# A change to a kernel

A Trainium2 kernel in raw Bass. Each change is traced through the code before it is run; then its result is given, and at the end why.

## The inputs

From the reference program:

~~~python
kernel_name = 'mk_decoder_preln_d1_seqx_r2_47ac77'
~~~

The reference program's inputs, by name, type and shape:

~~~text
x: float32 [16, 224, 512]
ctx_1024: float32 [16, 750, 512]
mask_1x1xSxS2_fk1: float32 [1, 1, 224, 750]
L0_attn_norm_w: float32 [512]
L0_attn_W_in: float32 [512, 2048]
L0_attn_conv_w: float32 [1024, 4]
L0_attn_conv_b: float32 [1024]
L0_attn_W_x: float32 [1024, 96]
L0_attn_W_dt: float32 [64, 1024]
L0_attn_b_dt: float32 [1024]
L0_attn_A_log: float32 [1024, 16]
L0_attn_D: float32 [1024]
L0_attn_W_out: float32 [1024, 512]
L0_xattn_Wq: float32 [512, 512]
L0_xattn_bq: float32 [512]
L0_xattn_Wk: float32 [512, 512]
L0_xattn_bk: float32 [512]
L0_xattn_Wv: float32 [512, 512]
L0_xattn_bv: float32 [512]
L0_xattn_Wo: float32 [512, 512]
L0_xattn_bo: float32 [512]
L0_ffn_w1: float32 [2048, 512]
L0_ffn_b1: float32 [2048]
L0_ffn_w2: float32 [512, 2048]
L0_ffn_b2: float32 [512]
~~~

## The kernel

This version passes the check below. Parts that the changes do not touch are left out, as marked.

~~~python
from contextlib import ExitStack
import numpy as np
import concourse.bass as bass
from concourse import mybir
P = 128
F32 = mybir.dt.float32
F32R = mybir.dt.float32r
ALU = mybir.AluOpType
ACT = mybir.ActivationFunctionType
AX_X = mybir.AxisListType.X
BANK = 512
EPS = 1e-5
# ... lines 13 to 53 left out
class Early:
    def __init__(self, mem, L, D, DI, R, N, KEYS, F, KC=125):
        TT, KD, M, FT = L // 2, D // P, DI // P, F // P
# ... lines 57 to 75 left out
        for name, shape, at, dtype in (
            ("x_0", [P, 4, D], place["keys0"], F32), ("x_1", [P, 4, D], place["hT"], F32),
            ("x_2", [P, 4, D], place["hT"] + 4 * row, F32), ("rows", [P, 4, D], place["v0"], F32),
            ("rowsT_hi", [P, KD, 4 * P], place["wq"], F32R), ("rowsT_lo", [P, KD, 4 * P], place["xt0"], F32R),
            *((f"{name}_w2_{i}", [P, D], at, dtype) for name, dtype in (("raw", F32), ("sign", F32R))
              for i, at in enumerate((place["keys0"] + 4 * row, place["v0"] + 4 * row, place["v0"] + 5 * row))),
# ... lines 82 to 94 left out
def mamba_phase(nc, t, x1_dram, bc_dram, du_dram, k_dram, v_dram, wsum, ident, shared, early):
    B, L, D = t["x"].shape
# ... lines 97 to 99 left out
    M = DI // P
# ... lines 101 to 110 left out
    SLOTS = G4 * M
# ... lines 112 to 118 left out
    KC = 125
    CHUNKS = t["ctxT"].shape[2] // KC
# ... lines 121 to 123 left out
    UNITS = 2 * CHUNKS
    OUTS = len(shared.kv_out)
    LAST = M - 2
# ... lines 127 to 130 left out
    with ExitStack() as stack:
# ... lines 132 to 166 left out
        S = mem.semaphores(
# ... lines 168 to 172 left out
            "tap", "conv", "z", "xs", "zs", "xd_ps", "xd", "bc", "dt_ps", "log_part", "square", "part",
# ... lines 174 to 180 left out
        ALL = B * SLOTS
        slots = range(-68, ALL + 50)
# ... lines 183 to 219 left out
        for n, slot in enumerate(kv_slot):
# ... lines 221 to 224 left out
        bank_of = {}
# ... lines 226 to 235 left out
        def pair_of_tiles(name, b, pair):
            return work[:, bank_of[name, b, pair], 0:2 * L].rearrange("p (j l) -> p j l", j=2)
        def tensor_program():
            freed = [None] * BANKS
            turn = [0]
            def take_bank(unit, sem, value):
                bank = bank_of[unit] = turn[0] % BANKS
                turn[0] += 1
                if freed[bank] is not None:
                    pe.wait_ge(*freed[bank])
                freed[bank] = (S[sem], value)
                return bank
# ... lines 248 to 257 left out
            def transpose_h(b):
                pe.wait_ge(S["h"], 2 * (b + 1))
                for half in range(2):
                    bank = take_bank(("hT", b, half), "hT", 2 * b + half + 1)
# ... lines 262 to 267 left out
            def project(b, name, pair):
# ... lines 269 to 271 left out
                bank = take_bank((name, b, pair), "z" if name == "z" else "conv", PAIRS * b + pair + 1)
# ... lines 273 to 278 left out
            def x_dbl(b):
                bank = take_bank(("xd", b, 0), "bc", b + 1)
# ... lines 281 to 285 left out
            def dt_raw(b, pair):
                bank = take_bank(("dt", b, pair), "part", PAIRS * b + pair + 1)
# ... lines 288 to 293 left out
            def out_proj(b, i):
                bank = take_bank(("o", b, i), "sum", 2 * b + i + 1)
# ... lines 296 to 298 left out
                for m in range(M):
                    if b == B - 1 and m == LAST:
# ... lines 301 to 312 left out
            def project_kv(n):
                chunk, side, half = n // 4, n % 2, n % 4 // 2
                bank = take_bank(("kv", n), "kv", n + 1)
# ... lines 316 to 331 left out
            for slot in slots:
# ... lines 333 to 344 left out
                for b in range(B):
                    if slot - b * SLOTS in O_SLOTS:
                        out_proj(b, O_SLOTS.index(slot - b * SLOTS))
# ... lines 348 to 351 left out
        def scalar_program():
# ... lines 353 to 383 left out
            def keep_hT(b):
                if b:
                    act.wait_ge(S["z_ps"], PAIRS * b)
                for half in range(2):
                    act.wait_ge(S["hT_ps"], 2 * b + half + 1)
                    for j in range(2):
                        k = 2 * half + j
                        e = act.activation(hT[:, k, :], work[:, bank_of["hT", b, half], j * L:(j + 1) * L],
                                           ACT.Copy, scale=norm_w[:, k:k + 1])
                    e.then_inc(S["hT"], 1)
            def keep_kv(n):
                out, bank = kv_out[n % OUTS], bank_of["kv", n]
# ... lines 396 to 406 left out
            def last_tap(b, pair):
                bank = bank_of["x", b, pair]
# ... lines 409 to 416 left out
            def keep_z(b, pair):
                bank = bank_of["z", b, pair]
# ... lines 419 to 436 left out
            def keep_xd(b):
                bank = bank_of["xd", b, 0]
# ... lines 439 to 457 left out
            def softplus_log(b, pair):
                n = PAIRS * b + pair
                cols = slice(2 * pair, 2 * pair + 2)
                act.wait_ge(S["part"], n + 1)
# ... lines 462 to 473 left out
            def wait_for_room():
                for name, value in (("xd_ps", B), ("dt_ps", PAIRS * B), ("hT_ps", 2 * B), ("z_ps", PAIRS * B), ("dt", B),
                                    ("u", B), ("part", PAIRS * B), ("gated", B - 1), ("du_out", 16 * B),
# ... lines 477 to 508 left out
            for slot in slots:
# ... lines 510 to 551 left out
        def vector_program():
# ... lines 553 to 563 left out
            def older_taps(b, pair):
                bank = bank_of["x", b, pair]
# ... lines 566 to 577 left out
            def softplus_series(b, pair):
# ... lines 579 to 584 left out
                dve.scalar_tensor_tensor(
                    out=dt[:, cols, :], in0=series, scalar=LOG1P_SMALL * (LOG1P_SMALL ** 2 / 3 - LOG1P_SMALL / 2 + 1),
                    in1=dt[:, cols, :], op0=ALU.min, op1=ALU.add).then_inc(S["part"], 1)
# ... lines 588 to 609 left out
            def add_residual(b, i):
                bank = bank_of["o", b, i]
# ... lines 612 to 640 left out
            for slot in slots:
# ... lines 642 to 658 left out
                for b in range(B):
                    at = slot - b * SLOTS
                    if at - 3 in O_SLOTS:
                        add_residual(b, O_SLOTS.index(at - 3))
# ... lines 663 to 665 left out
        def gpsimd_program():
# ... lines 667 to 700 left out
            def softplus_sum(b):
                pool.wait_ge(S["part"], PAIRS * (b + 1))
# ... lines 703 to 726 left out
            for slot in range(slots[0], ALL + 50):
# ... lines 728 to 742 left out
                if slot == ALL - 1:
                    gate_last(slice(0, LAST), PAIRS - 1)
                if slot == ALL + 4:
                    gate_last(slice(LAST, M), PAIRS)
                    rsqrt_of_next()
        def sync_program():
# ... lines 749 to 796 left out
            def load_ctx(chunk):
                if chunk >= 2:
                    sp.wait_ge(S["kv_ps"], 4 * (chunk - 1))
                b, first = chunk // (CHUNKS // 2), chunk % (CHUNKS // 2) * WIDE
# ... lines 801 to 815 left out
            for slot in slots:
# ... lines 817 to 831 left out
                for n in kept_at.get(slot - 1, ()):
                    store_kv(n)
                    if n % 4 == 3 and n // 4 + 2 < CHUNKS // 2 * B:
# ... lines 835 to 856 left out
def attention_phase(nc, t, x1_dram, x2_dram, k_dram, v_dram, mv_dram, mv2, row_mv, wsum, ident, shared, early, sps):
    B, D, KEYS = t["ctxT"].shape
# ... lines 859 to 861 left out
    HEADS = 16
    DH = D // HEADS
    GROUP = P // DH
    GROUPS = HEADS // GROUP
    SLOTS = HEADS
    KC = 125
    CHUNKS = KEYS // KC
    HALF = KEYS // 2
    PAIRS = CHUNKS // 2
    SCALE = float(DH) ** -0.5
    N_ALL = B * SLOTS
    assert KC * CHUNKS == KEYS and CHUNKS % 2 == 0 and 2 * L <= BANK
    pe, act, dve, pool, sp = nc.tensor, nc.scalar, nc.vector, nc.gpsimd, nc.sync
    with ExitStack() as stack:
        mem = Memory(nc, stack, "b_")
        wq, wo, bq, mask, ln, hT = (early[name] for name in ("wq", "wo", "bq", "mask", "ln", "hT"))
        bv = mem.sbuf("bv", [P, KD])
        bv_wide = mem.sbuf("bv_wide", [P, KD, TT])
        bo = mem.sbuf("bo", [P, D])
        stats1, mv1, var_eps, guess, tmp, rstd = (early[n] for n in ("stats", "mv", "var_eps", "guess", "tmp", "rstd"))
        keys = [early["keys0"], mem.sbuf("keys1", [P, GROUPS, KEYS])]
        q32 = [mem.sbuf(f"q32_{i}", [P, L]) for i in range(2)]
        v = [early["v0"], mem.sbuf("v1", [KC, CHUNKS, D])]
        xt = [early["xt0"], mem.sbuf("xt1", [TT, 2, D])]
        stats = mem.sbuf("stats", [TT, 2, 6])
        sc = [mem.sbuf(f"sc{i}", [TT, GROUP, KEYS]) for i in range(2)]
        half_min = mem.sbuf("half_min", [TT, 2, GROUP])
        nmax = mem.sbuf("nmax", [TT, 2, GROUP])
        esum = mem.sbuf("esum", [TT, 2, HEADS])
        rsum = mem.sbuf("rsum", [TT, 2, GROUP])
        rwide = mem.sbuf("rwide", [TT, 2, GROUP, DH])
        pT = [mem.sbuf(f"pT{i}", [KC, 2, GROUP * CHUNKS, TT]) for i in range(2)]
        rb = mem.sbuf("rb", [P, L])
        oT = [mem.sbuf(f"oT{i}", [P, GROUPS, L]) for i in range(2)]
        x2_var, x2_guess, x2_tmp = (mem.sbuf(name, [TT, 2]) for name in ("x2_var", "x2_guess", "x2_tmp"))
        alpha2 = mem.sbuf("alpha2", [P, KD])
        diag = mem.sbuf("diag", [P, KD, P])
        ones = mem.sbuf("ones", [P, P])
        last_w2 = mem.arena("last_w2", [P, D])
        raw_w2 = [*(early[f"raw_w2_{i}"] for i in range(3)), mem.inside("raw_w2_3", [P, D], last_w2)]
        s2 = [*(early[f"sign_w2_{i}"] for i in range(3)), mem.inside("sign_w2_3", [P, D], last_w2, F32R)]
        alpha1, alpha2_row, b1, b2 = (early[name] for name in ("alpha1", "alpha2_row", "b1", "b2"))
        rows_in, rows, rowsT = early["x_0"], early["rows"], (early["rowsT_hi"], early["rowsT_lo"])
        F = t["w1"].shape[0]
# ... lines 906 to 912 stand in the diff
            "bv_in", "bo_in", "w1_in", "k0", "k1",
            "xin0", "xin1", "xout0", "xout1", "stats1", "row_var", "row_log", "row_guess", "rstd",
            "ln", "res", "unit", "hT", "q32", "v0", "v1", "bv", "bo",
            "s_ps", "ttr", "nmax", "exp", "t_ps", "pt_act", "pt_dve",
# ... lines 917 to 923 stand in the diff
        def pairs_of(tile):
            return tile // PAIRS, tile % PAIRS
        def place(m, pair):
            first = m % 2 * 2 * CHUNKS + 4 * pair
            return pT[m // GROUP % 2][:, m // 2 % 2, first:first + 4, :]
        def transposed(tile):
            return tps[0:KC, tile % 2, 0:4 * TT].rearrange("p (c l) -> p c l", c=4)
        def tensor_program():
            freed = [None, None]
            count = [0]
            def take_bank(unit, sem, value):
                bank = bank_of[unit] = count[0] % 2
                count[0] += 1
                if freed[bank] is not None:
                    pe.wait_ge(*freed[bank])
                freed[bank] = (S[sem], value)
                return bank
            def signal(unit, instruction):
                unit_of[unit] = unit_of.get("last", 0) + 1
                unit_of["last"] = unit_of[unit]
                instruction.then_inc(S["unit"], 1)
            def transpose_h(b, part):
                bank = take_bank(("hT", b, part), "hT", 2 * (b - 1) + part + 1)
                pe.wait_ge(S["ln"], b)
                for k2 in range(2):
                    for i in range(2):
                        mm = pe.transpose(ups[:, bank, k2 * L + i * TT:k2 * L + (i + 1) * TT],
                                          ln[:, i, (2 * part + k2) * P:(2 * part + k2 + 1) * P], ident[0:TT, 0:TT])
                signal(("hT", b, part), mm)
            def value_bias():
                bank = take_bank("bv", "bo", 1)
                pe.wait_ge(S["bv"], 1)
                for k in range(KD):
                    mm = pe.matmul(ups[0:TT, bank, :], bv_wide[:, k, :], wo[:, k, :],
                                   start=(k == 0), stop=(k == KD - 1))
                signal("bv", mm)
            def project_q(b, g):
                G = b * GROUPS + g
                bank = take_bank(("q", G, 0), "q32", G + 1)
                if b:
                    pe.wait_ge(S["hT"], 2 * b)
                for k in range(KD):
                    mm = pe.matmul(ups[:, bank, 0:L], wq[:, k, g * P:(g + 1) * P], hT[:, k, :],
                                   start=(k == 0), stop=(k == KD - 1))
                signal(("q", G, 0), mm)
            def scores(n):
                G, i, half = n // GROUP, n // 2 % 2, n % 2
                b, g = G // GROUPS, G % GROUPS
                if b:
                    pe.wait_ge(S[f"k{b % 2}"], 16 * loads(b))
                pe.wait_ge(S["q32"], G + 1)
                if n:
                    pe.wait_ge(S["ttr"], GROUP * n)
                for j in range(GROUP):
                    rows = slice(j * DH, (j + 1) * DH)
                    mm = pe.matmul(sps[0:TT, j, 0:HALF], q32[G % 2][rows, i * TT:(i + 1) * TT],
                                   keys[b % 2][rows, g, half * HALF:(half + 1) * HALF], start=True, stop=True)
                mm.then_inc(S["s_ps"], 1)
            def transpose_p(m, pair):
                tile = m * PAIRS + pair
                pe.wait_ge(S["exp"], 2 * m + (1 if pair == 0 else 2))
                if tile >= 2:
                    n, before = pairs_of(tile - 2)
                    if before == 1:
                        pe.wait_ge(S["pt_dve"], n + 1)
                    else:
                        pe.wait_ge(S["pt_act"], 2 * n + before // 2 + 1)
                for c in range(4):
                    head, chunk = divmod(4 * pair + c, CHUNKS)
                    mm = pe.transpose(tps[0:KC, tile % 2, c * TT:(c + 1) * TT],
                                      sc[m // 2 % 2][:, 2 * (m % 2) + head, chunk * KC:(chunk + 1) * KC],
                                      ident[0:TT, 0:TT])
                mm.then_inc(S["t_ps"], 1)
            def spread_sums(G):
                bank = take_bank(("r", G, 0), "rb", G + 1)
                pe.wait_ge(S["rwide"], G + 1)
                for i in range(2):
# ... lines 1001 to 1019 stand in the diff
                for g in range(GROUPS):
                    mm = pe.matmul(ups[0:TT, bank, :], oT[b % 2][:, g, i * TT:(i + 1) * TT], wo[:, g, :],
                                   start=(g == 0), stop=(g == GROUPS - 1))
                signal(("o", b, i), mm)
            def spread_alpha():
                bank = take_bank("alpha", "alpha2_row", 1)
                pe.wait_ge(S["const"], KD + 1)
                for k in range(KD):
                    mm = pe.matmul(ups[:, bank, k * P:(k + 1) * P], ones[:], diag[:, k, :], start=True, stop=True)
                signal("alpha", mm)
            def transpose_rows(k):
                bank = take_bank(("rows", k), "rows_lo", k + 1)
                pe.wait_ge(S["rows"], 1)
                for i in range(4):
                    mm = pe.transpose(ups[:, bank, i * P:(i + 1) * P], rows[:, i, k * P:(k + 1) * P], ident[:])
                signal(("rows", k), mm)
            def hidden(f):
                pe.wait_ge(S["s1"], KD)
                pe.wait_ge(S["rows_lo"], KD)
                pe.wait_ge(S["ttr"], GROUP * N_ALL)
                for k in range(KD):
                    for part in range(2):
                        mm = pe.matmul(sps[:, f, 0:T], shared.s1[:, k, f * P:(f + 1) * P], rowsT[part][:, k, :],
                                       start=(k == 0 and part == 0), stop=(k == KD - 1 and part == 1))
                mm.then_inc(S["f_ps"], 1)
            for slot in slots:
                before = 2 <= slot <= N_ALL + 1
                if slot == 3:
                    value_bias()
                if slot == 8:
# ... lines 1050 to 1078 stand in the diff
                hidden(f)
            pe.wait_ge(S["f_ps"], 3)
        def scalar_program():
            def keep_hT(b, part):
                act.wait_ge(S["unit"], unit_of["hT", b, part])
                act.wait_ge(S["unit"], unit_of["q", b * GROUPS - 1, 0])
                act.activation(hT[:, 2 * part:2 * part + 2, :],
                               ups[:, bank_of["hT", b, part], 0:2 * L].rearrange("p (k l) -> p k l", k=2),
                               ACT.Copy).then_inc(S["hT"], 1)
            def guess_rsqrt(b):
                act.wait_ge(S["row_var"], b)
                act.activation(guess[:], var_eps[:], ACT.Ln).then_inc(S["row_log"], 1)
                act.wait_ge(S["row_log"], b)
                act.activation(guess[:], guess[:], ACT.Exp, scale=-0.5).then_inc(S["row_guess"], 1)
            def keep_q(G):
                g = G % GROUPS
                act.wait_ge(S["unit"], unit_of["q", G, 0])
                if G >= 2:
                    act.wait_ge(S["s_ps"], GROUP * (G - 1))
                act.activation(q32[G % 2][:], ups[:, bank_of["q", G, 0], 0:L], ACT.Identity, bias=bq[:, g:g + 1],
                               scale=SCALE).then_inc(S["q32"], 1)
            def exponential(n):
                block, j = n // GROUP, n % GROUP
                G = block // 2
                head = G % GROUPS * GROUP + j
                act.wait_ge(S["nmax"], block + 1)
                if G >= GROUPS:
                    act.wait_ge(S["rwide"], G - GROUPS + 1)
                act.activation(sc[block % 2][:, j, :], sc[block % 2][:, j, :], ACT.Exp, scale=-1.0,
                               bias=nmax[:, block % 2, j:j + 1],
                               accum_out=esum[:, block % 2, head:head + 1]).then_inc(S["exp"], 1)
            def keep_pT(m, pair):
                tile = m * PAIRS + pair
                act.wait_ge(S["t_ps"], tile + 1)
                if m >= 2 * GROUP:
                    act.wait_ge(S["pv"], m // GROUP - 1)
                act.activation(place(m, pair), transposed(tile), ACT.Copy).then_inc(S["pt_act"], 1)
            def keep_sums(G):
                act.wait_ge(S["unit"], unit_of["r", G, 0])
                if G:
                    act.wait_ge(S["oT"], G)
                act.activation(rb[:], ups[:, bank_of["r", G, 0], 0:L], ACT.Copy).then_inc(S["rb"], 1)
            def sign_w1(k):
                act.wait_ge(S["w1_in"], 16)
                act.activation(shared.s1[:, k, :], shared.raw_1[:, k, :], ACT.Sign).then_inc(S["s1"], 1)
            def sign_w2(i):
                act.wait_ge(S["w2_in"], 16 * 4)
                act.activation(s2[i][:], raw_w2[i][:], ACT.Sign).then_inc(S["w2"], 1)
            def guess_rsqrt_x2(b):
                act.wait_ge(S["x2_var"], b + 1)
                act.activation(x2_guess[:], x2_var[:], ACT.Ln).then_inc(S["x2_log"], 1)
                act.wait_ge(S["x2_log"], b + 1)
                act.activation(x2_guess[:], x2_guess[:], ACT.Exp, scale=-0.5).then_inc(S["x2_guess"], 1)
            def keep_rows(k):
                act.wait_ge(S["unit"], unit_of["rows", k])
                act.wait_ge(S["unit"], unit_of["q", B * GROUPS - 1, 0])
                act.activation(rowsT[0][:, k, :], ups[:, bank_of["rows", k], :], ACT.Copy).then_inc(S["rows_hi"], 1)
            for slot in slots:
                before = 2 <= slot <= N_ALL + 1
                if slot - 3 * SLOTS in range(KD):
                    sign_w1(slot - 3 * SLOTS)
# ... lines 1140 to 1170 stand in the diff
        def vector_program(steps):
            def stats_of_x1(b):
                dve.wait_ge(S[f"xin{b % 2}"], 16 * loads(b))
                for i in range(2):
                    steps.after(dve.bn_stats(stats1[:, i, :], xt[b % 2][:, i, :]))
                steps.settle()
                if b >= 2:
                    dve.wait_ge(S["ln"], b - 1)
                    dve.wait_ge(S["row_var"], b - 1)
                for i in range(2):
                    e = dve.bn_aggr(mv1[:, i, :], stats1[:, i, :])
                e.then_inc(S["stats1"], 1)
            def normalise(b):
                dve.wait_ge(S["stats1"], b)
                dve.wait_ge(S["rstd"], b)
                if b >= 2:
                    dve.wait_ge(S["unit"], unit_of["hT", b - 1, 1])
                for i in range(2):
                    e = dve.tensor_scalar(ln[:, i, :], xt[b % 2][:, i, :], mv1[:, i, 0:1], rstd[:, i:i + 1],
                                          ALU.subtract, ALU.mult)
                e.then_inc(S["ln"], 1)
            def widen_bv():
                dve.wait_ge(S["bv_in"], 16)
                dve.tensor_copy(bv_wide[:], bv[:].unsqueeze(2).broadcast_to([P, KD, TT])).then_inc(S["bv"], 1)
            def fold_bv():
                dve.wait_ge(S["unit"], unit_of["bv"])
                dve.wait_ge(S["bo_in"], 16)
                dve.tensor_tensor(bo[0:TT, :], bo[0:TT, :], ups[0:TT, bank_of["bv"], :], ALU.add).then_inc(S["bo"], 1)
            def negate_and_mask(n):
                block, half = n // 2, n % 2
                cols = slice(half * HALF, (half + 1) * HALF)
                dve.wait_ge(S["s_ps"], n + 1)
                if half == 0 and block:
                    dve.wait_ge(S["nmax"], block)
                if half == 0 and block >= 2:
                    dve.wait_ge(S["t_ps"], 2 * PAIRS * (block - 1))
                for j in range(GROUP):
                    dve.tensor_tensor_reduce(
                        out=sc[block % 2][:, j, cols], in0=sps[0:TT, j, 0:HALF], in1=mask[:, block % 2, cols],
                        scale=-1.0, scalar=3.0e38, op0=ALU.add, op1=ALU.min,
                        accum_out=half_min[:, half, j:j + 1]).then_inc(S["ttr"], 1)
                if half:
                    dve.wait_ge(S["ttr"], GROUP * (n + 1))
                    dve.tensor_tensor(nmax[:, block % 2, :], half_min[:, 0, :], half_min[:, 1, :],
                                      ALU.min).then_inc(S["nmax"], 1)
            def keep_pT(m):
                tile = m * PAIRS + 1
                dve.wait_ge(S["t_ps"], tile + 1)
                if m >= 2 * GROUP:
                    dve.wait_ge(S["pv"], m // GROUP - 1)
                dve.tensor_copy(place(m, 1), transposed(tile)).then_inc(S["pt_dve"], 1)
            def invert_sums(b, g):
                G = b * GROUPS + g
                dve.wait_ge(S["exp"], 2 * GROUP * (G + 1))
                if G:
                    dve.wait_ge(S["unit"], unit_of["r", G - 1, 0])
                steps.after(dve.reciprocal(rsum[:], esum[:, :, g * GROUP:(g + 1) * GROUP]))
                steps.settle()
                for i in range(2):
                    e = dve.tensor_copy(rwide[:, i], rsum[:, i, :].unsqueeze(2).broadcast_to([TT, GROUP, DH]))
                e.then_inc(S["rwide"], 1)
            def scale_o(b, g):
                G = b * GROUPS + g
                dve.wait_ge(S["pv"], G + 1)
                dve.wait_ge(S["rb"], G + 1)
                if b >= 2:
                    dve.wait_ge(S["unit"], unit_of["o", b - 2, 1])
                dve.tensor_tensor(oT[b % 2][:, g, :], ups[:, bank_of["pv", G, 0], 0:L], rb[:],
                                  ALU.mult).then_inc(S["oT"], 1)
            def add_residual(b, i):
                dve.wait_ge(S["unit"], unit_of["o", b, i])
                dve.wait_ge(S["res"], b + 1)
                dve.tensor_tensor(xt[b % 2][:, i, :], xt[b % 2][:, i, :], ups[0:TT, bank_of["o", b, i], :],
# ... lines 1244 to 1251 left out
                dve.wait_ge(S["x2_read"], b + 1)
                for i in range(2):
                    e = dve.bn_aggr(mv2[:, 2 * b + i, :], stats[:, i, :])
                e.then_inc(S["stats"], 1)
            def scales():
                dve.tensor_scalar(alpha1[:], wsum[:, 0:FT], 1.0 / D, None, ALU.mult)
                dve.tensor_reduce(alpha2[:], wsum[:, FT:].rearrange("p (r c) -> p r c", c=F // D), AX_X,
                                  ALU.add).then_inc(S["alpha2"], 1)
                dve.wait_ge(S["alpha2"], 1)
                for k in range(KD):
                    dve.tensor_scalar(diag[:, k, :], ident[:], alpha2[:, k:k + 1], 1.0 / F, ALU.mult,
                                      ALU.mult).then_inc(S["const"], 1)
                dve.memset(ones[:], 1.0).then_inc(S["const"], 1)
            def keep_alpha():
                dve.wait_ge(S["unit"], unit_of["alpha"])
                dve.tensor_copy(alpha2_row[:], ups[:, bank_of["alpha"], 0:D]).then_inc(S["alpha2_row"], 1)
            def normalise_rows():
                dve.wait_ge(S["rows_in"], 16)
                dve.wait_ge(S["mv_in0"], 16)
                dve.wait_ge(S["pv"], GROUPS * (B - 1))
                for i in range(4):
                    e = dve.tensor_scalar(rows[:, i, :], rows_in[:, i, :], row_mv[:, i, 0:1], row_mv[:, i, 1:2],
                                          ALU.subtract, ALU.mult)
                e.then_inc(S["rows"], 1)
            def split_rows(k):
                dve.wait_ge(S["rows_hi"], k + 1)
                dve.wait_ge(S["unit"], unit_of["hT", B - 1, 1])
                dve.wait_ge(S["xout0"], 16 * (B // 2))
                dve.tensor_tensor(rowsT[1][:, k, :], ups[:, bank_of["rows", k], :], rowsT[0][:, k, :].bitcast(F32),
                                  ALU.subtract).then_inc(S["rows_lo"], 1)
            for slot in slots:
                before = 2 <= slot <= N_ALL + 1
                if slot == 2:
                    widen_bv()
                if slot == 6:
                    scales()
                if slot == 9:
                    keep_alpha()
                if slot == 5:
# ... lines 1291 to 1309 stand in the diff
                for b in range(B):
# ... lines 1311 to 1319 stand in the diff
        def gpsimd_program():
            steps = Steps(pool, S["pool_step"])
            def rsqrt_of_rows(b):
                pool.wait_ge(S["stats1"], b)
                if b >= 2:
                    pool.wait_ge(S["row_guess"], b - 1)
                pool.tensor_scalar(var_eps[:], mv1[:, :, 1], EPS, None, ALU.add).then_inc(S["row_var"], 1)
                pool.wait_ge(S["row_guess"], b)
                pool.wait_ge(S["row_var"], b)
                if b >= 2:
                    pool.wait_ge(S["ln"], b - 1)
                newton_rsqrt(steps, rstd[:], guess[:], var_eps[:], tmp[:]).then_inc(S["rstd"], 1)
            def rsqrt_of_x2(b):
                pool.wait_ge(S["stats"], b + 1)
                if b:
                    pool.wait_ge(S["x2_guess"], b)
                pool.tensor_scalar(x2_var[:], mv2[:, 2 * b:2 * b + 2, 1], EPS, None, ALU.add).then_inc(S["x2_var"], 1)
                pool.wait_ge(S["x2_guess"], b + 1)
                pool.wait_ge(S["x2_var"], b + 1)
                newton_rsqrt(steps, mv2[:, 2 * b:2 * b + 2, 1], x2_guess[:], x2_var[:], x2_tmp[:]).then_inc(S["x2_rstd"], 1)
            def add_bo(b):
                if b:
                    pool.wait_ge(S["ln"], b)
                else:
                    pool.wait_ge(S["bo"], 1)
                for i in range(2):
                    e = pool.tensor_tensor(xt[b % 2][:, i, :], xt[b % 2][:, i, :], bo[0:TT, :], ALU.add)
                e.then_inc(S["res"], 1)
# ... lines 1348 to 1358 stand in the diff
                if b >= 2:
                    sp.wait_ge(S[f"xout{b % 2}"], 16 * (b // 2))
                    sp.wait_ge(S["x2_read"], b - 1)
                sp.dma_start(xt[b % 2][:], x1_dram[b].rearrange("(i p) d -> p i d", p=TT)).then_inc(S[f"xin{b % 2}"], 16)
            def load_k(b):
                if b >= 2:
                    sp.wait_ge(S["s_ps"], SLOTS * (b - 1))
                sp.dma_start(keys[b % 2][:], k_dram[b]).then_inc(S[f"k{b % 2}"], 16)
            def store_x2(b):
                sp.wait_ge(S["x2"], 2 * (b + 1))
                sp.dma_start(x2_dram[b].rearrange("(i p) d -> p i d", p=TT), xt[b % 2][:]).then_inc(S[f"xout{b % 2}"], 16)
            def store_stats(b):
                sp.wait_ge(S["x2_rstd"], b + 1)
                sp.dma_start(mv_dram[b].rearrange("(i p) c -> p i c", p=TT),
                             mv2[:, 2 * b:2 * b + 2, :]).then_inc(S["stats_out"], 16)
            def load_v(b):
                if b >= 2:
                    sp.wait_ge(S["pv"], GROUPS * (b - 1))
                sp.dma_start(v[b % 2][:], v_dram[b].rearrange("(c p) d -> p c d", p=KC)).then_inc(S[f"v{b % 2}"], 16)
            def load_w1():
                sp.dma_start(shared.raw_1[:], t["w1T"].rearrange("(k p) f -> p k f", p=P)).then_inc(S["w1_in"], 16)
            def load_mv(first, last, sem):
                sp.wait_ge(S["stats_out"], 16 * -(-last * P // L))
                sp.dma_start(row_mv[:, first:last, :],
                             mv_dram.rearrange("b l c -> (b l) c").rearrange("(n p) c -> p n c", p=P)[:, first:last, :]
                             ).then_inc(S[sem], 16)
            def load_rows():
                sp.wait_ge(S["s_ps"], SLOTS * (B - 1))
                sp.dma_start(rows_in[:], x2_dram.rearrange("b l d -> (b l) d").rearrange("(n p) d -> p n d", p=P)[:, 0:4, :]
                             ).then_inc(S["rows_in"], 16)
            def load_w2():
                sp.wait_ge(S["pv"], GROUPS * (B - 1))
                for i in range(4):
                    sp.dma_start(raw_w2[i][:], t["w2T"][i * P:(i + 1) * P, :]).then_inc(S["w2_in"], 16)
            ready = (B - 1) * L // P
            for slot in slots:
                if slot == 2 * SLOTS:
                    load_w1()
                if slot == LAST - SLOTS:
                    load_mv(0, 4, "mv_in0")
# ... lines 1399 to 1416 stand in the diff
            for b in range(B - 2, B):
                sp.wait_ge(S[f"xout{b % 2}"], 16 * (b // 2 + 1))
            sp.wait_ge(S["biases"], 16 * 2)
        act.dma_start(bv[:], t["bv"]).then_inc(S["bv_in"], 16)
        act.dma_start(bo[:], t["bo"].partition_broadcast(P)).then_inc(S["bo_in"], 16)
        for dst, src in ((b1[:], t["b1"]), (b2[:], t["b2"].partition_broadcast(P))):
            act.dma_start(dst, src).then_inc(S["biases"], 16)
        tensor_program()
        scalar_program()
        vector_program(Steps(dve, S["dve_step"]))
        gpsimd_program()
        sync_program()
        mem.end()
        return s2
def ffn_phase(nc, t, x2_dram, mv_dram, out, row_mv, ident, shared, early, first_s2, sps):
    B, L, D = x2_dram.shape
    TILES = 4
    T = TILES * P
    STEPS = B * L // T
    KD = D // P
    F = t["w1"].shape[0]
    FT = F // P
    LAG = 2
    assert T <= BANK and D <= BANK and B * L % T == 0
    pe, act, dve, pool, sp = nc.tensor, nc.scalar, nc.vector, nc.gpsimd, nc.sync
    with ExitStack() as stack:
        mem = Memory(nc, stack, "c_")
        s1 = shared.s1
        QUARTER = F // D
        b1, b2, alpha1, alpha2_row = (early[name] for name in ("b1", "b2", "alpha1", "alpha2_row"))
        places = [mem.arena(f"w2_{a}", [P, QUARTER, D]) for a in range(1, KD)]
        w2 = [mem.inside(f"raw_w2_{a}", [P, QUARTER, D], place) for a, place in enumerate(places, 1)]
        signs = [mem.inside(f"sign_w2_{a}", [P, QUARTER, D], place, F32R) for a, place in enumerate(places, 1)]
        s2 = [*(tile[:] for tile in first_s2), *(tile[:, i, :] for tile in signs for i in range(QUARTER))]
        xt = [early[f"x_{i}"] for i in range(3)]
        ln = early["rows"]
        hT = [[early["rowsT_hi"], early["rowsT_lo"]], [mem.sbuf(f"hT1_{n}", [P, KD, T], F32R) for n in ("hi", "lo")]]
        g32 = [mem.sbuf(f"g32_{i}", [P, T]) for i in range(2)]
# ... lines 1455 to 1458 left out
        S = mem.semaphores(
            *(f"w2_{a}" for a in range(1, KD)), "xin0", "xin1", "xin2", "xout0", "xout1", "xout2", "mv_in", "sign", "ln", "res", "h_ps", "h_hi", "h_lo", "f_ps", "gelu", "g_hi", "g_lo", "o_ps", "o_tile", "prod", "sum")
# ... lines 1461 to 1463 left out
        slots = range(STEPS * FT + LAG + 1)
        ALL = STEPS * FT
        MADE = 3
        ready = (B - 1) * L // P
        def tensor_program():
# ... lines 1469 to 1475 left out
            def hidden(n):
# ... lines 1477 to 1481 left out
                for k in range(KD):
                    for part in range(2):
                        mm = pe.matmul(fps[:, n % 3, 0:T], s1[:, k, f * P:(f + 1) * P], hT[c % 2][part][:, k, :],
                                       start=(k == 0 and part == 0), stop=(k == KD - 1 and part == 1))
                mm.then_inc(S["f_ps"], 1)
            def second(n):
# ... lines 1488 to 1491 left out
                for i in range(TILES):
                    if f == 0 and c:
                        pe.wait_ge(S["prod"], TILES * (c - 1) + i + 1)
                    for part in range(2):
                        mm = pe.matmul(ops[:, i, :], gT[n % (LAG + 1)][part][:, i * P:(i + 1) * P], s2[f],
                                       start=(f == 0 and part == 0), stop=(f == FT - 1 and part == 1))
# ... lines 1498 to 1501 left out
            for slot in slots:
# ... lines 1503 to 1510 left out
        def loads(c):
            return c // 3 + (c % 3 > 0)
# ... lines 1513 to 1518 left out
        def scalar_program():
# ... lines 1520 to 1535 left out
            for slot in slots:
# ... lines 1537 to 1544 left out
        def vector_program():
            def normalise(c):
                dve.wait_ge(S[f"xin{c % 3}"], 16 * loads(c))
# ... lines 1548 to 1573 left out
            for slot in slots:
# ... lines 1575 to 1584 left out
        def gpsimd_program():
# ... lines 1586 to 1602 left out
            for slot in slots:
# ... lines 1604 to 1611 left out
        def sync_program():
# ... lines 1613 to 1616 left out
            def load_mv():
                sp.dma_start(row_mv[:, ready:, :], mv_dram.rearrange("b l c -> (b l) c").rearrange("(n p) c -> p n c", p=P)
                             [:, ready:, :]).then_inc(S["mv_in"], 16)
# ... lines 1620 to 1625 left out
            for slot in slots:
# ... lines 1627 to 1640 left out
    B, L, D = t["x"].shape
# ... lines 1642 to 1689 left out
~~~

## The check

Each version is built for the chip and then run in the instruction-level simulator with its race detector on. The run must end, and the outputs must be finite and agree with the reference within bounds. A version can fail by a data race, a semaphore race, a deadlock, NaN or inf, wrong values, a read of memory that it has not written, or a refusal by the build. The simulator fills memory that was never written with NaN and refuses most reads of bytes that still belong to an earlier tile.

## Change 1, to the kernel above

~~~diff
--- before.py
+++ after.py
@@ -906,7 +906,8 @@
         FT = F // P
         T = 4 * P
         LAST = (B - 1) * SLOTS
-        ROWS_AT = (LAST + 13, LAST + 15, LAST + 16, LAST + 17)
+        ROWS_AT = (LAST + 12, LAST + 13, LAST + 16, LAST + 17)
+        Q_AT = (-2, 1, 5, 9)
         tps = mem.psum("tps", [P, 2, BANK])
         ups = mem.psum("ups", [P, 2, BANK])
         S = mem.semaphores(
@@ -917,7 +918,7 @@
             "rwide", "rb", "pv", "oT", "x2", "x2_read", "stats", "stats_out", "dve_step", "pool_step",
             "x2_var", "x2_log", "x2_guess", "x2_rstd", "biases", "const", "alpha2", "alpha2_row", "s1", "mv_in0", "mv_in1",
             "rows_in", "w2_in", "w2", "rows", "rows_hi", "rows_lo", "f_ps")
-        slots = range(-6, B * SLOTS + SLOTS // 2 + 2)
+        slots = range(-6, B * SLOTS + SLOTS // 2 + 5)
         unit_of, bank_of = {}, {}
         def loads(b):
             return b // 2 + b % 2
@@ -1001,19 +1002,22 @@
                     mm = pe.matmul(ups[:, bank, i * TT:(i + 1) * TT], rwide[:, i].rearrange("p j d -> p (j d)"),
                                    ident[0:TT, 0:TT], start=True, stop=True)
                 signal(("r", G, 0), mm)
-            def weigh_v(b, g):
+            def weigh_v(b, g, part):
                 G = b * GROUPS + g
-                bank = take_bank(("pv", G, 0), "oT", G + 1)
-                pe.wait_ge(S["pt_act"], 2 * GROUP * (G + 1))
-                pe.wait_ge(S["pt_dve"], GROUP * (G + 1))
-                if b:
-                    pe.wait_ge(S[f"v{b % 2}"], 16 * loads(b))
-                for c in range(CHUNKS):
+                if part == 0:
+                    take_bank(("pv", G, 0), "oT", G + 1)
+                    pe.wait_ge(S["pt_act"], 2 * GROUP * (G + 1))
+                    pe.wait_ge(S["pt_dve"], GROUP * (G + 1))
+                    if b:
+                        pe.wait_ge(S[f"v{b % 2}"], 16 * loads(b))
+                bank = bank_of["pv", G, 0]
+                for c in range(part * CHUNKS // 2, (part + 1) * CHUNKS // 2):
                     for j in range(GROUP):
                         mm = pe.matmul(ups[j * DH:(j + 1) * DH, bank, 0:L],
                                        v[b % 2][:, c, (g * GROUP + j) * DH:(g * GROUP + j + 1) * DH],
                                        pT[G % 2][:, :, j * CHUNKS + c, :], start=(c == 0), stop=(c == CHUNKS - 1))
-                mm.then_inc(S["pv"], 1)
+                if part:
+                    mm.then_inc(S["pv"], 1)
             def out_proj(b, i):
                 bank = take_bank(("o", b, i), "x2", 2 * b + i + 1)
                 pe.wait_ge(S["oT"], GROUPS * (b + 1))
@@ -1050,29 +1054,34 @@
                     spread_alpha()
                 if 0 <= slot < N_ALL:
                     scores(slot)
+                if 3 <= slot <= N_ALL + 1:
+                    transpose_p(slot - 3, 2)
                 if before:
                     transpose_p(slot - 2, 0)
                 for b in range(B):
                     at = slot - b * SLOTS
-                    if -3 <= at < -3 + SLOTS and (at + 3) % 4 == 0:
-                        project_q(b, (at + 3) // 4)
-                    if 6 <= at < 6 + SLOTS and (at - 6) % 4 == 0:
-                        weigh_v(b, (at - 6) // 4)
+                    if at in Q_AT:
+                        project_q(b, Q_AT.index(at))
+                for b in range(B):
+                    at = slot - b * SLOTS
+                    for part in range(2):
+                        if 6 <= at - part < 6 + SLOTS and (at - part - 6) % 4 == 0:
+                            weigh_v(b, (at - part - 6) // 4, part)
                 if before:
                     transpose_p(slot - 2, 1)
+                if slot == N_ALL + 1:
+                    transpose_p(slot - 2, 2)
                 for b in range(B):
                     at = slot - b * SLOTS
-                    if at == -4 and b:
+                    if at == -3 and b:
                         transpose_h(b, 0)
                         transpose_h(b, 1)
-                    if 6 <= at < 6 + SLOTS and (at - 6) % 4 == 0:
-                        spread_sums(b * GROUPS + (at - 6) // 4)
+                    if 7 <= at < 7 + SLOTS and (at - 7) % 4 == 0:
+                        spread_sums(b * GROUPS + (at - 7) // 4)
                     if at == SLOTS + 4:
                         out_proj(b, 0)
-                    if at == SLOTS + 7:
+                    if at == SLOTS + 8:
                         out_proj(b, 1)
-                if before:
-                    transpose_p(slot - 2, 2)
                 if slot in ROWS_AT:
                     transpose_rows(ROWS_AT.index(slot))
             for f in range(3):
@@ -1140,31 +1149,33 @@
                 if slot - LAST - 10 in range(4):
                     sign_w2(slot - LAST - 10)
                 ready = 1 <= slot <= N_ALL
+                if ready and slot % 2 == 0:
+                    exponential(2 * slot - 2)
+                if 3 <= slot <= N_ALL + 1:
+                    keep_pT(slot - 3, 2)
                 if before:
                     keep_pT(slot - 2, 0)
-                if ready and slot % 2 == 0:
-                    exponential(2 * slot - 2)
                 for b in range(B):
                     at = slot - b * SLOTS
-                    if -3 <= at < -3 + SLOTS and (at + 3) % 4 == 0:
-                        keep_q(b * GROUPS + (at + 3) // 4)
+                    if at in Q_AT:
+                        keep_q(b * GROUPS + Q_AT.index(at))
+                if ready:
+                    exponential(2 * slot - 1 - slot % 2)
                 for b in range(B):
                     at = slot - b * SLOTS
-                    if at == -5 and b:
+                    if at == -4 and b:
                         guess_rsqrt(b)
-                    if at == -4 and b:
+                    if at == -3 and b:
                         keep_hT(b, 0)
                         keep_hT(b, 1)
-                    if 6 <= at < 6 + SLOTS and (at - 6) % 4 == 0:
-                        keep_sums(b * GROUPS + (at - 6) // 4)
-                    if at == SLOTS + 9:
+                    if 7 <= at < 7 + SLOTS and (at - 7) % 4 == 0:
+                        keep_sums(b * GROUPS + (at - 7) // 4)
+                    if at == SLOTS + 10:
                         guess_rsqrt_x2(b)
-                if ready:
-                    exponential(2 * slot - 1 - slot % 2)
-                if before:
-                    keep_pT(slot - 2, 2)
                 if ready and slot % 2:
                     exponential(2 * slot - 1)
+                if slot == N_ALL + 1:
+                    keep_pT(slot - 2, 2)
                 if slot in ROWS_AT:
                     keep_rows(ROWS_AT.index(slot))
             act.preload_act_table_set("gelu_and_others")
@@ -1291,19 +1302,19 @@
                     fold_bv()
                 for b in range(B):
                     at = slot - b * SLOTS
-                    if 7 <= at < 7 + SLOTS and (at - 7) % 4 == 0:
-                        scale_o(b, (at - 7) // 4)
+                    if 8 <= at < 8 + SLOTS and (at - 8) % 4 == 0:
+                        scale_o(b, (at - 8) // 4)
                 if 0 <= slot < N_ALL:
                     negate_and_mask(slot)
                 for b in range(B):
                     at = slot - b * SLOTS
-                    if at == -6 and b:
+                    if at == -5 and b:
                         stats_of_x1(b)
-                    if at == -5 and b:
+                    if at == -4 and b:
                         normalise(b)
                     if 6 <= at < 6 + SLOTS and (at - 6) % 4 == 0:
                         invert_sums(b, (at - 6) // 4)
-                    if at == SLOTS + 8:
+                    if at == SLOTS + 9:
                         row_stats(b)
                 if before:
                     keep_pT(slot - 2)
@@ -1311,9 +1322,9 @@
                     at = slot - b * SLOTS
                     if at == SLOTS + 4:
                         add_residual(b, 0)
-                    if at == SLOTS + 7:
+                    if at == SLOTS + 8:
                         add_residual(b, 1)
-                if slot == LAST + 11:
+                if slot == LAST + 10:
                     normalise_rows()
                 if slot in ROWS_AT:
                     split_rows(ROWS_AT.index(slot))
@@ -1348,11 +1359,11 @@
             for slot in slots:
                 for b in range(B):
                     at = slot - b * SLOTS
-                    if at == -6 and b:
+                    if at == -5 and b:
                         rsqrt_of_rows(b)
-                    if at == -6:
+                    if at == -5:
                         add_bo(b)
-                    if at == SLOTS + 8:
+                    if at == SLOTS + 9:
                         rsqrt_of_x2(b)
         def sync_program():
             def load_x1(b):
@@ -1399,18 +1410,19 @@
                 if slot == LAST + 4:
                     load_rows()
                     load_w2()
-                if slot == LAST + 9:
+                if slot == LAST + 13:
                     load_mv(4, ready, "mv_in1")
                 for b in range(B):
                     at = slot - b * SLOTS
                     if at == -6 and b:
                         load_k(b)
-                    if at == -8 and b:
+                    if at == -7 and b:
                         load_x1(b)
                     if at == -4 and b:
                         load_v(b)
-                    if at == SLOTS + 8:
+                    if at == SLOTS + 9:
                         store_x2(b)
+                    if at == SLOTS + 12:
                         store_stats(b)
             sp.wait_ge(S["mv_in1"], 16)
             sp.wait_ge(S["stats_out"], 16 * B)
~~~

### Trace

1. The diff, hunk by hunk.
- `ROWS_AT` moves its first two slots to LAST+12 and LAST+13, and `Q_AT = (-2, 1, 5, 9)` is new.
- `slots` ends three slots later.
- `weigh_v` gains `part`, so one accumulation group in `ups` spans two slots and `pv` rises only in part 1.
- PE order: `transpose_p(.,2)` goes to the next slot; q, pv, hT, r and the second o shift. They touch `tps`, `ups`, `t_ps`, `unit`.
- ACT order: exponentials and `keep_pT` are rearranged; `keep_q`, `guess_rsqrt`, `keep_hT`, `keep_sums`, `guess_rsqrt_x2` shift.
- DVE: `scale_o`, `stats_of_x1`, `normalise`, `row_stats`, `add_residual(b,1)`, `normalise_rows` shift by one slot.
- Pool: at -5 and SLOTS+9.
- SP: `load_mv(4,..)`, `load_x1`, `store_x2`, `store_stats` shift.

2. Shapes. Four `Q_AT` entries with SLOTS = 16 give GROUPS = 4, GROUP = 4. Pairs 0 to 2 give PAIRS = 3, CHUNKS = 6. `part * CHUNKS // 2` gives 0..3 and 3..6: every chunk once, start at c=0, stop at c=5.

3. Slots. The latest event is `store_stats` at SLOTS+12, slot N_ALL+12. The range ends at 16B+8+5 = N_ALL+13 exclusive, so it is reached. The earliest b=0 event moved is `add_bo(0)` at -5, inside -6 onward.

4. Does anything take the bank of an open pv group? PE takes, slot mod 16, in steady state: 1 q1; 2 pv3 (old b); 3 r3; 4 o0; 5 q2; 6 pv0; 7 r0; 8 o1; 9 q3; 10 pv1; 11 r1; 13 hT0, hT1; 14 q0 (next b), pv2; 15 r2. In slot 14 the q loop precedes the weigh loop. Part 1 precedes `spread_sums` in slots 7, 11, 15, 19. No `take_bank` falls between the two parts, and `scores` and `transpose_p` write `sps` and `tps`. The Trainium skill's PSUM page says a first matmul clears its whole bank over the quadrants it writes; heads sit on separate 32-partition quadrants and no foreign start enters that bank. The group survives.

5. Does each bank wait get met? A take waits for the consumer of the unit two back.
- pv0 (6) on o0: `x2`, DVE slot 4. r0 (7) on q2. o1 (8) on pv0: `oT` from `scale_o`, near the top of DVE slot 8, which needs `rb` from ACT slot 7.
- q3 (9) on r0. pv1 (10) on o1: `add_residual`, slot 8. hT0 (13) on pv1: `scale_o`, slot 12.
- q0 (14) on hT0, pv2 (14) on hT1: `keep_hT`, ACT slot 13. r2 on q0; q1 (17) on pv2: `scale_o`, slot 16. pv3 (18) on r2, r3 on q1, o0 (20) on pv3: `scale_o`, slot 20.
All come from earlier slots, or from instructions not behind the waiter.

6. First trip: q0 (-2), q1 (1), bv (3), q2 (5), pv0 (6), r0 (7), alpha (8), q3 (9), pv1 (10). `spread_alpha` stands before `scores(8)` and waits for `oT` 1. Could DVE need `scores(8)` first? No: `scale_o(0,0)` precedes `negate_and_mask(8)`. ACT slot 7 reaches `keep_sums` after `exponential(12)`, whose `nmax` 4 comes from mask 7. pv1 waits for `alpha2_row`, DVE slot 9. No cycle.

7. Transposes. PE in slot s issues (s-3,2), (s-2,0), (s-2,1): tiles 3m-1, 3m, 3m+1 with m = s-2, ascending, so `t_ps` of tile+1 still means that tile. ACT keeps (m,0) in slot m+2 and (m,2) at the start of m+3, before (m+1,0), so `pt_act` still counts 2m+1 then 2m+2. The first (0,2) is at slot 3. The last trip, slot N_ALL+1, does (N_ALL-2,2), then (N_ALL-1,0), (.,1), (.,2) at the end on both engines. Every tile appears once.

8. Can the late pair 2 lock DVE? For even s, block = s/2, `negate_and_mask(s)` waits `t_ps` 6(block-1) = 3(s-2), whose last tile is (s-3,2). PE issues it in slot s after `scores(s)`, which needs only `ttr` of slot s-1. The tile needs `pt_act` 2(s-3)+1, ACT slot s-1. At s=12 this is tile 29 and `t_ps` 30. It clears, and it still guards the overwrite of `sc`.

9. Exponentials. Both parities issue 2s-2 then 2s-1. Even s needs masks through s-1, odd s through s. `transpose_p` for m in slot m+2 needs `exp` up to 2m+2, made in slot m+1. Sound.

10. `weigh_v` G=0, slot 6: `pt_act` 8 includes (3,2), transposed earlier in PE slot 6 and kept by ACT near the top of slot 6; `pt_dve` 4 is from DVE slot 5. Part 1 relies on part 0's waits, earlier on the same queue. Reuse of `pT` waits `pv` m//4-1, raised only in part 1 at slot 7, before m=8 in slot 10. `load_v` is covered likewise.

11. q and LayerNorm. q32 for g is made at -2, 1, 5, 9 and needed at 0, 4, 8, 12; `keep_q` waits `s_ps` 4(G-1) for its buffer. `keep_hT` (13) waits for q3 of the old b (9). `normalise` in DVE slot 12 waits `rstd`, thus ACT `guess_rsqrt` in slot 12; ACT's work before it needs no later DVE instruction. Pool rows work follows DVE stats in slot 11, which waits for `xin`.

12. `load_x1(b)` at -7 coincides with `store_x2(b-2)` at 25-32 = -7. The loop is ascending in b, so the store is issued first, and `xout` plus `x2_read` (DVE slot 9, same phase) then hold the load. It stalls SP but ends. The full 16 per wait is what the DMA page demands.

13. Could `stats_out` be met by other increments? Before `load_mv(4,..)` at LAST+13, B-1 stores have been issued, the last at LAST+12; before the change also B-1, at LAST+8 and LAST+9. For `load_mv(0,4)` at LAST-16, B-3 stores precede in either version. No issue set changed. `store_stats` waits `x2_rstd`, made from slots 25 and 26.

14. Last trip, offsets from LAST: pv1 10, r1 11, rows0 12, rows1 13, pv2 14, r2 15, rows2 16, rows3 17, pv3 18, r3 19, o0 20, o1 24. pv2 waits `rows_lo` 1: `split_rows(0)` at the end of DVE slot 12, whose `xout0` comes from the store at slot 9. r2 waits `rows_lo` 2, slot 13. rows2 waits for pv2's `oT`, slot 16. `normalise_rows` at 10 keeps its waits `rows_in`, `mv_in0` and `pv` GROUPS*(B-1) (now slot 3). `keep_rows` at 12 waits for the last q, slot 9, before overwriting `wq`. All guards remain.

15. Left out: the middle of `add_residual` and `row_stats`; neither is edited. Weighing up: no fault was found. The riskiest new access is the pv accumulation left open over a slot boundary in a two-bank `ups`; it closes in part 1, with the stop at c=5, before any later `take_bank`. The forecast is a pass, the residual risk being a wait cycle across engines.

Verdict before the run: it passes the check (chance of passing: 90 in 100).

### Result

The version passed the check. It also gave the right result on a Trainium2 chip.

## Why change 1 passed

A near version deadlocked:

~~~text
DeadlockException: Deadlock detected!
simulate(): machine quiescent with 5 timeline(s) still parked — deadlock:
  Core 0: DVE waits for ACT, ACT waits for PE, PE waits for DVE.
  Core 0: DVE is stuck at I-35650 (EventSemaphore, just before kernel.py:1291): b_rows_hi (Sem155) is 1 and must be >= 2. ACT I-32040 (Activation, kernel.py:1144) would add 1, but comes 1 instruction after I-32039, where ACT is stuck; 2 more instructions would add to it.
[cut]
~~~

From that version to this one:

~~~diff
--- before.py
+++ after.py
@@ -907,5 +907,5 @@
         T = 4 * P
         LAST = (B - 1) * SLOTS
-        ROWS_AT = (LAST + 13, LAST + 15, LAST + 16, LAST + 17)
+        ROWS_AT = (LAST + 12, LAST + 13, LAST + 16, LAST + 17)
         Q_AT = (-2, 1, 5, 9)
         tps = mem.psum("tps", [P, 2, BANK])
@@ -1325,5 +1325,5 @@
                     if at == SLOTS + 8:
                         add_residual(b, 1)
-                if slot == LAST + 11:
+                if slot == LAST + 10:
                     normalise_rows()
                 if slot in ROWS_AT:
~~~

The place most likely to break is the last stretch, where `transpose_rows` shares the two `ups` banks with the pv groups. Each `take_bank` waits for the reader of the unit two takes back, and `split_rows` stands on the same DVE queue as `scale_o`, which frees a pv bank.

In the near version `ROWS_AT` holds LAST+15. The takes run rows0 (13), pv2 (14), r2 (15), rows1 (15), so rows1 waits for pv2's `oT`. That comes from `scale_o` at `8 <= at`, slot LAST+16, behind `split_rows(1)` in slot LAST+15. `split_rows(1)` waits for `rows_hi` 2, ACT's `keep_rows(1)` waits for rows1, and PE waits for DVE. The message agrees: `b_rows_hi` is 1 and must be >= 2, with ACT on PE and PE on DVE. PE's own line is cut, but by the printed code the only wait of PE there that needs a DVE instruction still to come is that of rows1 for `oT`.

With `ROWS_AT = (LAST + 12, LAST + 13, LAST + 16, LAST + 17)`, rows1 waits for r1's `rb` instead. rows0 and rows2 wait for the `scale_o` at the top of DVE slots 12 and 16, ahead of that slot's `split_rows`. The earlier kernel was safe at LAST+15 because `scale_o` ran there at `7 <= at`.

The rule, that a wait must not depend on a later instruction of its own in-order queue, comes from the code and the message.

The trace in hindsight. Step 14 decided it: it lists the takes of the last trip and finds rows2 on pv2's `oT` at slot 16. It is thin, though. It leaves out rows0's wait on pv1's `oT`, met at the top of DVE slot 12, and does not say that `scale_o` stands before `split_rows` in slot 16. Step 15 names the open pv group as riskiest, while the near version fell to the rows order.

Step 8 is false in "needs only `ttr` of slot s-1": `scores` also waits for `q32` G+1 and, for b above 0, the `k` load. The conclusion stands. Step 12 uses `x2_read`, whose increment is left out. The result settles the doubt about a wait cycle across engines.

To carry over. When bank takes or their consumers move by a slot in a two-bank rotation, list the takes again, last trip included. For each, check that the freeing instruction stands ahead of any wait on the same engine that depends on that take.
